# A change to a kernel

A Trainium2 kernel in Tile. Each change is traced through the code before it is run; then its result is given, and at the end why.

## The inputs

From the reference program:

~~~python
kernel_name = 'mk_sandwich_d2_jaxref_r8_0720e9'
~~~

The reference program's inputs, by name, type and shape:

~~~text
L0_attn_h: float32 [2, 512, 256]
L0_attn_wq: float32 [2048, 256]
L0_attn_bq: float32 [2048]
L0_attn_wk: float32 [2048, 256]
L0_attn_bk: float32 [2048]
L0_attn_wv: float32 [2048, 256]
L0_attn_bv: float32 [2048]
L0_attn_wo: float32 [256, 2048]
L0_attn_bo: float32 [256]
L0_attn_ln_g: float32 [256]
L0_attn_ln_b: float32 [256]
L0_ffn_gate_W_packed: int32 [2048, 128]
L0_ffn_gate_scales: float32 [2048, 8]
L0_ffn_up_W_packed: int32 [2048, 128]
L0_ffn_up_scales: float32 [2048, 8]
L0_ffn_down_W_packed: int32 [256, 1024]
L0_ffn_down_scales: float32 [256, 64]
L1_attn_W_qkv: float32 [768, 256]
L1_attn_W_out: float32 [256, 256]
L1_ffn_lut: float32 [16]
L1_ffn_gate_idx: int32 [688, 256]
L1_ffn_up_idx: int32 [688, 256]
L1_ffn_down_idx: int32 [256, 688]
~~~

## The kernel

This version passes the check below. Parts that the changes do not touch are left out, as marked.

~~~python
import math
from collections import deque
from contextlib import ExitStack
import concourse.bass as bass
import concourse.tile as tile
from concourse import mybir
from concourse._compat import with_exitstack
from concourse.masks import make_identity
F32 = mybir.dt.float32
I32 = mybir.dt.int32
F8 = mybir.dt.float8e4
U8 = mybir.dt.uint8
SIGN = 0x80808080 - (1 << 32)
REST3 = 0x1C1C1C1C
AF = mybir.ActivationFunctionType
ALU = mybir.AluOpType
P = 128
B = 2
S = 512
D = 256
NT = S // P
NK = D // P
NH = 16
HG = 2
NG = NH // HG
DK = 128
MLP = 2048
UNIT = 512
NU = MLP // UNIT
HT = 2
TU = HT * P
NUNIT = B * NT // HT
TURNED = [P, 4, NK, HT, 32]
INTER = 688
NO = -(-INTER // P)
EPS = 1e-5
EPS_LIN = 1e-9
NEG = -1e30
WARM = 9
REST = INTER - (NO - 1) * P
class Times:
    def __init__(self):
        self.seen = {}
        self.floor = {}
    @staticmethod
    def part(ap):
        size = ap.free_nbytes() // ap.free_size()
        lo = ap.offset % ap.ap[0][0]
        hi = lo + sum((n - 1) * step for step, n in tuple(ap.ap)[1:]) + 1
        return ap.name, lo * size, hi * size
    @staticmethod
    def on_chip(a):
        return hasattr(a, "rearrange") and hasattr(a, "space") and bass.MemoryType.DRAM not in str(a.space)
    def written(self, *aps):
        last = 0.0
        for ap in aps:
            name, lo, hi = self.part(ap)
            for a, b, end, write, _ in self.seen.get(name, ()):
                if write and a < hi and lo < b:
                    last = max(last, end)
        return last
    def start(self, who, outs, ins):
        at = 0.0
        for ap in (*outs, *ins):
            name, lo, hi = self.part(ap)
            at = max(at, self.floor.get(name, 0.0))
            for a, b, end, write, by in self.seen.get(name, ()):
                if by != who and a < hi and lo < b and (write or any(ap is o for o in outs)):
                    at = max(at, end + 0.12)
        return at
    def add(self, who, end, outs, ins):
        for aps, write in ((outs, True), (ins, False)):
            for ap in aps:
                name, lo, hi = self.part(ap)
                seen = self.seen.setdefault(name, [])
                seen.append((lo, hi, end, write, who))
                if len(seen) > 64:
                    del seen[:32]
    def end(self, name):
        return max((e for _, _, e, _, _ in self.seen.get(name, ())), default=0.0)
class Engine:
    def __init__(self, who, engine, times):
        self.who, self.engine, self.times = who, engine, times
        self.busy, self.fills, self.filling, self.table = 0.0, deque(), False, None
        self.spans = deque(maxlen=8)
        self.other = None
    def cost(self, name, n, more, psum):
        if self.who == "DVE":
            if n <= 4:
                return 0.15
            return {
                "tensor_scalar": 0.17 + n / (960 if psum else 1950),
                "copy_predicated": 0.19 + n / 960,
                "scalar_tensor_tensor": 0.2 + n / 940,
# ... lines 95 to 97 left out
                "transpose": 0.06 + n / 1000,
            }.get(name, 0.15 + n / 960)
        if self.who == "ACT":
            func = more.get("func")
            table = {AF.Exp: 1, AF.Gelu_apprx_tanh: 2, AF.Silu: 3}.get(func, self.table)
            load = 1.28 if table != self.table else 0.0
            self.table = table
            return load + 0.2 + n / 1000 + 0.1 * ("accum_out" in more)
        if n <= 4:
            return 0.57 if more.get("pow") else 0.25
        return 0.05 + n / 420
    def fill(self, until):
        self.filling = True
        while self.fills:
            us, reads, write = self.fills[0]
            if self.busy + us > until or (reads is not None and self.times.written(reads) > self.busy):
                break
            self.fills.popleft()
            write()
        self.filling = False
    def flush(self):
        self.filling = True
        while self.fills:
            self.fills.popleft()[2]()
        self.filling = False
    def __getattr__(self, name):
        write = getattr(self.engine, name)
        def written(*args, **more):
            out = args[0] if args else more["out"]
            outs = [a for a in (out, more.get("accum_out")) if Times.on_chip(a)]
            ins = [
                a
                for a in (*args[1:], *(a for k, a in more.items() if k not in ("out", "accum_out")))
                if Times.on_chip(a)
            ]
            start = self.times.start(self.who, outs, ins)
            if name == "dma_start":
                self.busy = max(self.busy, start) + (0.8 if len(outs) + len(ins) == 2 else 0.45)
                self.times.add("DMA", self.busy + 3.4, outs, ins)
                return write(*args, **more)
            if self.fills and not self.filling:
                self.fill(start - 0.1)
            start = max(start, self.busy)
            psum = any("PS" in str(a.space) for a in (*outs, *ins))
            if self.other and not psum and name in Engine.HELD:
                for a, b in self.other.spans:
                    if a <= start < b:
                        start = b
            kind = dict(more)
            if name == "activation":
                kind["func"] = args[2]
            if ALU.pow in args:
                kind["pow"] = True
            n = max(math.prod(a.shape[1:]) for a in (*outs, *ins))
            self.busy = start + self.cost(name, n, kind, psum)
            self.spans.append((start, self.busy))
            self.times.add(self.who, self.busy, outs, ins)
            return write(*args, **more)
        return written
    HELD = ("tensor_scalar", "tensor_tensor", "scalar_tensor_tensor", "copy_predicated", "tensor_mul", "tensor_add")
# ... lines 158 to 183 left out
):
    nc = tc.nc
    ctx.enter_context(tc.manual_schedule())
    const = ctx.enter_context(tc.tile_pool(name="const", bufs=1))
    acts = ctx.enter_context(tc.tile_pool(name="acts", bufs=4))
    small = ctx.enter_context(tc.tile_pool(name="small", bufs=6))
    fw = ctx.enter_context(tc.tile_pool(name="fw", bufs=1))
    w1 = ctx.enter_context(tc.tile_pool(name="w1", bufs=1))
    fh = ctx.enter_context(tc.tile_pool(name="fh", bufs=2))
    psum = ctx.enter_context(tc.tile_pool(name="psum", bufs=2, space=bass.MemoryType.PSUM))
    times = Times()
    vector, scalar = Engine("DVE", nc.vector, times), Engine("ACT", nc.scalar, times)
    pool, sync = Engine("POOL", nc.gpsimd, times), Engine("SP", nc.sync, times)
    vector.other = pool
    banks = {}
    def bank(tag):
        tile = psum.tile([P, 512], F32, tag=tag, name=f"ps_{tag}")
        used = banks.setdefault(tag, deque(maxlen=2))
        if len(used) == 2:
            times.floor[tile.name] = times.end(used[0])
        used.append(tile.name)
        return tile
    now = [0.0]
    chains = []
    behind = deque()
    def begin(chain, delay=0.0):
        chains.append([now[0] + delay, chain])
    def poll():
        while True:
            due = [c for c in chains if c[0] <= now[0]]
            if not due:
                return
            c = min(due, key=lambda c: c[0])
            wait = next(c[1], None)
            if wait is None:
                chains.remove(c)
            else:
                c[0] = now[0] + wait
    def catch_up():
        if behind:
            behind.popleft()()
    def finish_chains():
        while chains:
            now[0] = max(now[0], min(c[0] for c in chains))
            poll()
    def matmul(out, lhsT, rhs, start, stop, **more):
        nc.tensor.matmul(out, lhsT=lhsT, rhs=rhs, start=start, stop=stop, **more)
        now[0] = max(now[0], times.start("PE", [out], [lhsT, rhs]))
        now[0] += (math.prod(rhs.shape[1:]) / 0.6 + 5) / 1e3
        times.add("PE", now[0], [out], [lhsT, rhs])
    def transpose(out, in_):
        nc.tensor.transpose(out, in_, ident)
        now[0] = max(now[0], times.start("PE", [out], [in_])) + 0.11
        times.add("PE", now[0], [out], [in_])
    def until(*aps):
        return max(0.0, times.written(*aps) - now[0])
    x0 = [const.tile([P, NT, D], F32, name=f"x0_{b}") for b in range(B)]
    cols_sb = const.tile([P, 3 * NH + 2 * NK], F32, name="cols_sb")
    for t in range(NT):
        sync.dma_start(out=x0[0][:, t, :], in_=x[0][t * P : (t + 1) * P, :])
    sync.dma_start(out=cols_sb, in_=cols)
    cos_sb = const.tile([P, S], F32, name="cos_sb")
    sin_sb = const.tile([P, S], F32, name="sin_sb")
    bo_sb = const.tile([P, D], F32, name="bo_sb")
    lut_sb = const.tile([P, 16], F32, name="lut_sb")
    def col(kind, i):
        at = {"q": 0, "k": NH, "v": 2 * NH, "g": 3 * NH, "b": 3 * NH + NK}[kind] + i
        return cols_sb[:, at : at + 1]
    FULL = NO - 1
    wg = w1.tile([P, NK, FULL * P + 64 + REST], F32, name="wg")
    wu = w1.tile([P, NK, FULL * P], F32, name="wu")
    wd = w1.tile([P, NO, D], F32, name="wd")
    differ = const.tile([P, 8], I32, name="differ")
    mhalf = const.tile([P, NT], F32, name="mhalf")
    pool.memset(wu[:, 1, :P], 1.0)
    pool.memset(mhalf, -0.5)
    scalar.activation(small.tile([P, 1], F32, tag="ve", name="early"), mhalf[:, :1], AF.Identity)
    ident = const.tile([P, P], F32, name="ident")
    make_identity(nc, ident)
    mask = const.tile([P, S], F32, name="mask")
    def half(t, u):
        return t[:, HT * (u % 2) : HT * (u % 2) + HT, :]
    xs = [half(x0[u // 2], u) for u in range(NUNIT)]
    def chunk(t, kc):
        return t[:, :, kc].rearrange("p a j t -> p j a t")
    def stats(y, eps):
        st = small.tile([P, 6], F32, tag="st", name="st")
        mv = small.tile([P, 2], F32, tag="mv", name="mv")
        vector.bn_stats(st, y)
        vector.bn_aggr(mv, st)
        ve = small.tile([P, 1], F32, tag="ve", name="ve")
        pool.tensor_scalar(ve, mv[:, 1:2], eps, None, ALU.add)
        rstd = small.tile([P, 1], F32, tag="rstd", name="rstd")
        pool.tensor_tensor(rstd, ve, mhalf[:, :1], ALU.pow)
        shift = small.tile([P, 1], F32, tag="shift", name="shift")
        pool.tensor_scalar(shift, mv[:, 0:1], rstd, -1.0, ALU.mult, ALU.mult)
        return rstd, shift
    def add_scaled(x, y, rstd):
        vector.scalar_tensor_tensor(x, y, rstd, x, ALU.mult, ALU.add)
    def norms(u, y, stage, to, eps=EPS, strided=False):
        x = [xs[u][:, j, :] for j in range(HT)]
        first = [stats(t, eps) for t in y]
        second = []
        for j in range(HT):
            yield until(first[j][0])
            add_scaled(x[j], y[j], first[j][0])
            second.append(stats(x[j], EPS))
        n = acts.tile([P, HT, D], F32, tag="ln", name=f"ln{stage}_{u}")
        by_blocks = (u, stage) != (NUNIT - 1, 3)
        for j in range(HT):
            rstd, shift = second[j]
            yield until(rstd, shift)
            to_n, from_x = n[:, j, :], x[j]
            if not by_blocks:
                to_n = to_n.rearrange("p (k f c) -> p k f c", k=NK, c=4)
                from_x = from_x.rearrange(
                    "p (c f k) -> p k f c" if strided else "p (k c f) -> p k f c", k=NK, c=4
                )
            elif strided:
                to_n = to_n.rearrange("p (k m) -> p k m", k=NK)
                from_x = from_x.rearrange("p (m k) -> p k m", k=NK)
            scalar.activation(to_n, from_x, AF.Identity, bias=shift, scale=rstd)
        yield until(n)
        if by_blocks:
            tr = acts.tile([P, 4, NK, HT, 32], F32, tag="ln", name=f"tr{stage}_{u}")
            for j in range(HT):
                vector.transpose(
                    tr[:, :, :, j, :], n[:, j, :].rearrange("p (k c f) -> p c k f", k=NK, c=4)
                )
            for a in range(4):
                sync.dma_start(
                    out=to[:, a].rearrange("p k j t -> p (k j t)"),
                    in_=tr[32 * a : 32 * a + 32].rearrange("f c k j t -> f c (k j t)"),
                )
        else:
            pt = bank("t")
            for kc in range(NK):
                for j in range(HT):
                    transpose(
                        pt[:, kc * TU + j * P : kc * TU + (j + 1) * P],
                        n[:, j, kc * P : (kc + 1) * P],
                    )
            for kc in range(NK):
                scalar.copy(
                    to[:, :, kc].rearrange("p a j t -> p j a t"),
                    pt[:, kc * TU : (kc + 1) * TU].rearrange("p (j a t) -> p j a t", j=HT, a=4),
                )
        for j in range(HT):
            scalar.activation(x[j], x[j], AF.Identity, bias=first[j][1])
        yield until(to)
    terms = deque()
    def look_up_in(scratch, pieces):
        n = [to.shape[-1] for _, to in pieces]
        ix = [scratch[:, 3 + j % 2, : n[j]].bitcast(I32) for j in range(len(pieces))]
        def fetch(j):
            if j < len(pieces):
                sync.dma_start(out=ix[j], in_=pieces[j][0])
        fetch(0)
        def term(j, i):
            if i == 2:
                fetch(j + 1)
            to = pieces[j][1]
            e = to if i == 0 else scratch[:, i % 3, : n[j]]
            vector.tensor_scalar(
                e, ix[j], float(i), lut_sb[:, i : i + 1], ALU.is_equal, ALU.mult
            )
            if i:
                pool.tensor_add(to, to, e)
        terms.extend(lambda j=j, i=i: term(j, i) for j in range(len(pieces)) for i in range(16))
    def select_in(scratch, pieces):
        n = [to.shape[-1] for _, to in pieces]
        ix = [scratch[j % 2][:, : n[j]].bitcast(I32) for j in range(len(pieces))]
        words = lut_sb.bitcast(I32)
        def fetch(j):
            if j < len(pieces):
                sync.dma_start(out=ix[j], in_=pieces[j][0])
        def piece(j):
            to = pieces[j][1].bitcast(I32)
            m0, m1, m2, *s = (t[:, : n[j]].bitcast(I32) for t in scratch[2:])
            m3 = ix[j]
            def mask(m, bit):
                return lambda: vector.tensor_scalar(m, ix[j], 1 << bit, None, ALU.bitwise_and)
            def pair(t, i):
                return lambda: vector.tensor_scalar(
                    t,
                    m0,
                    differ[:, i : i + 1],
                    words[:, 2 * i : 2 * i + 1],
                    ALU.bitwise_and,
                    ALU.bitwise_xor,
                )
            def pick(t, m, other):
                return lambda: vector.copy_predicated(t, m, other)
            def first():
                fetch(j + 1)
                vector.tensor_scalar(
                    m0, ix[j], 31, 31, ALU.logical_shift_left, ALU.arith_shift_right
                )
            steps = [
                first, mask(m1, 1), pair(to, 0), pair(s[0], 1), pick(to, m1, s[0]),
                mask(m2, 2), pair(s[0], 2), pair(s[1], 3), pick(s[0], m1, s[1]), pick(to, m2, s[0]),
                mask(m3, 3), pair(s[0], 4), pair(s[1], 5), pick(s[0], m1, s[1]),
                pair(s[1], 6), pair(s[2], 7), pick(s[1], m1, s[2]), pick(s[0], m2, s[1]),
                pick(to, m3, s[0]),
# ... lines 388 to 390 left out
            return [
                (one if i in picks else two, None if i else ix[j], step) for i, step in enumerate(steps)
            ]
        fetch(0)
        for j in range(len(pieces)):
            vector.fills.extend(piece(j))
    def look_up(n):
        for _ in range(min(n, len(terms))):
            terms.popleft()()
    wg_u, wu_u, wd_u = [], [], []
    xT1 = [None] * NUNIT
    with ExitStack() as at:
        wp = at.enter_context(tc.tile_pool(name="wp", bufs=2))
        vp = at.enter_context(tc.tile_pool(name="vp", bufs=2))
        qk = at.enter_context(tc.tile_pool(name="qk", bufs=2))
        pr = at.enter_context(tc.tile_pool(name="pr", bufs=2))
        ac = at.enter_context(tc.tile_pool(name="ac", bufs=1))
        dq = at.enter_context(tc.tile_pool(name="dq", bufs=1))
        wts = {}
        def load(name, gg, part=None):
            if gg >= B * NG:
                return
            src = {"q": wq, "k": wk, "v": wv, "o": wo}[name]
            if not part:
                shape = {"o": [P, HG, D], "v": [P, NK, HG * DK]}.get(name, [P, HG, NK, DK])
                wts[name, gg] = wp.tile(shape, F32, tag=f"w{name}", name=f"w{name}_{gg}")
            if part is None:
                sync.dma_start(out=wts[name, gg], in_=src[gg % NG])
            else:
                sync.dma_start(out=wts[name, gg][:, part], in_=src[gg % NG][:, part])
        first, second = slice(0, TU), slice(TU, S)
        load("q", 0, 0)
        sync.dma_start(out=sin_sb[:, first], in_=sin[:, first])
        load("k", 0, 0)
        sync.dma_start(out=cos_sb[:, first], in_=cos[:, first])
        sync.dma_start(out=sin_sb[:, second], in_=sin[:, second])
        sync.dma_start(out=cos_sb[:, second], in_=cos[:, second])
        load("v", 0)
        load("q", 0, 1)
        load("k", 0, 1)
        load("v", 1)
        sync.dma_start(out=lut_sb, in_=lut.to_broadcast([P, 16]))
        load("q", 1)
        load("k", 1)
        load("o", 0)
        sync.dma_start(out=bo_sb, in_=bo.to_broadcast([P, D]))
        sync.dma_start(out=x0[1], in_=x[1].rearrange("(t p) d -> p t d", p=P))
        warm = bank("o")
        def warm_up(n):
            for _ in range(n):
                nc.tensor.matmul(warm[:, :P], lhsT=wu[:, 1, :P], rhs=wu[:, 1, :P], start=True, stop=True)
        warm_up(WARM)
        xTv = [ac.tile([P, NK, S], F32, name=f"xTv_{b}") for b in range(B)]
        xT0 = [
            ac.tile([P, NK, S] if b == 0 else [P, 4, NK, NT, 32], F32, name=f"xT0_{b}") for b in range(B)
        ]
        acc = ac.tile([P, NT, D], F32, name="h")
        turned = ac.tile([P, 4, 13, 32], F32, name="turned")
        pool.memset(mask, 0.0)
        vector.memset(turned, 0.0)
        holder = [None]
        def first_norms(b, wait):
            n = [
                acts.tile([P, HT, D], F32, tag="ln", name=f"n0_{b}_{j}") for j in range(NT // HT)
            ]
            st = small.tile([P, NT, 6], F32, tag="st0", name="st0", bufs=2)
            mv = small.tile([P, NT, 2], F32, tag="mv0", name="mv0", bufs=2)
            ve = small.tile([P, 2, NT], F32, tag="ve0", name="ve0", bufs=2)
            rstd = small.tile([P, 2, NT], F32, tag="rstd0", name="rstd0", bufs=2)
            shift = small.tile([P, 2, NT], F32, tag="shift0", name="shift0", bufs=2)
            def factors(k, ts, scale, more):
                vector.tensor_scalar(
                    ve[:, k, ts], mv[:, ts, 1], scale, more, ALU.mult, ALU.add
                )
                pool.tensor_tensor(rstd[:, k, ts], ve[:, k, ts], mhalf[:, ts], ALU.pow)
            def shifted(k, ts):
                vector.scalar_tensor_tensor(
                    shift[:, k, ts], mv[:, ts, 0], -1.0, rstd[:, k, ts], ALU.mult, ALU.mult
                )
            def norm(k, t, to):
                scalar.activation(
                    to,
                    x0[b][:, t, :],
                    AF.Identity,
                    bias=shift[:, k, t : t + 1],
                    scale=rstd[:, k, t : t + 1],
                )
            def finished(t):
                shifted(0, slice(t, t + 1))
                norm(0, t, n[t // HT][:, t % HT, :])
            def statistics(t):
                vector.bn_stats(st[:, t, :], x0[b][:, t, :])
            def variance(t):
                vector.bn_aggr(mv[:, t, :], st[:, t, :])
            def factor(t):
                factors(0, slice(t, t + 1), 1.0 + EPS, EPS * EPS)
            def spread(t):
                return (
                    n[t // HT][:, t % HT, :].rearrange("p (k f c) -> p k f c", k=NK, c=4),
                    x0[b][:, t, :].rearrange("p (k c f) -> p k f c", k=NK, c=4),
                )
            def centred(t):
                to, x = spread(t)
                vector.tensor_scalar(
                    to,
                    x,
                    mv[:, t, 0:1],
                    rstd[:, 0, t : t + 1],
                    ALU.subtract,
                    ALU.mult,
                )
            def turn(pt, kc, t):
                transpose(pt, n[t // HT][:, t % HT, kc * P : (kc + 1) * P])
            def affine(engine, to, pt, kc):
                if engine is scalar:
                    scalar.activation(to, pt, AF.Identity, bias=col("b", kc), scale=col("g", kc))
                else:
                    vector.tensor_scalar(to, pt, col("g", kc), col("b", kc), ALU.mult, ALU.add)
            if wait:
# ... lines 510 to 533 left out
                for kc in range(NK):
                    x = xT0[b][:, :, kc].rearrange("p a j t -> p a (j t)")
                    affine(scalar, x, x, kc)
                    yield wait
            else:
                minus = wu[:, 0, :P]
                scalar.mul(minus, ident, -1.0)
                def diagonal(t):
                    scalar.activation(
                        wu[:, 0, (t + 1) * P : (t + 2) * P],
                        minus,
                        AF.Identity,
                        scale=rstd[:, 0, t : t + 1],
                    )
# ... lines 548 to 553 left out
                for t in range(HT):
                    diagonal(t)
                quarters = [[bank(tag) for _ in range(NK)] for tag in "ts"]
                for t in range(HT):
                    for kc in range(NK):
                        matmul(
                            quarters[0][kc][:, t * P : (t + 1) * P],
                            n[0][:, t, kc * P : (kc + 1) * P],
                            wu[:, 0, (t + 1) * P : (t + 2) * P],
                            True,
                            True,
                        )
                centred(2)
# ... lines 567 to 580 left out
            for kc in range(NK):
                (scalar.copy if kc or wait else pool.tensor_copy)(
                    xTv[b][:, kc, :].rearrange("p (t a j) -> p t j a", t=NT, j=4),
                    xT0[b][:, kc, :].rearrange("p (t j a) -> p t j a", t=NT, j=4)
                    if b == 0
                    else xT0[b][:, :, kc].rearrange("p j t a -> p t j a"),
                )
            yield 30.0
            while holder[0] is not None:
                yield 4.0
            holder[0] = b
            every = slice(0, NT)
            factors(1, every, 1.0, EPS)
            yield 2.0
# ... lines 595 to 602 left out
        def dequantised(packed, scales, u, name, w):
            cs = slice(u * UNIT, (u + 1) * UNIT)
            pk = dq.tile([P, UNIT], I32, tag="pk", name=f"pk_{name}{u}")
            sync.dma_start(out=pk, in_=packed[:, cs])
            sc = dq.tile([P, UNIT], F32, tag="sc", name=f"sc_{name}{u}")
            if name == "d":
                sync.dma_start(
                    out=sc, in_=scales[:, cs].unsqueeze(1).to_broadcast([8, P // 8, UNIT])
                )
            else:
                for half in range(2):
                    sync.dma_start(
                        out=sc[64 * half : 64 * half + 64],
                        in_=scales[4 * half : 4 * half + 4, cs]
                        .unsqueeze(0)
                        .to_broadcast([P // 8, 4, UNIT]),
                    )
            p8 = dq.tile([P, UNIT], U8, tag="p8", name="p8")
            c8 = dq.tile([P, 2, UNIT], U8, tag="c8", name="c8")
            t8 = dq.tile([P, UNIT], U8, tag="t8", name="t8")
# ... lines 623 to 638 left out
            def values():
                vector.scalar_tensor_tensor(
                    w,
                    c8.bitcast(F8),
                    64.0,
                    sc.unsqueeze(1).to_broadcast([P, 2, UNIT]),
                    ALU.mult,
                    ALU.mult,
                )
            behind.extend([lambda: scalar.copy(p8, pk), bits, values])
        jobs = deque()
        for u in range(NU):
            for src, sc, name, to in ((gate_p, gate_s, "g", wg_u), (up_p, up_s, "u", wu_u)):
                w = fw.tile([P, 2, UNIT], F32, name=f"w{name}{u}")
                jobs.append((src, sc, u, name, w))
                to.append(w)
        for u in range(NU):
            w = fw.tile([P, 2, UNIT], F32, name=f"wd{u}")
            jobs.append((down_p, down_s, u, "d", w))
            wd_u.append(w)
        scratch = fh.tile([P, 5, wg.shape[-1]], F32, tag="hT", name="scratch", bufs=1)
        look_up_in(scratch, [(gate_i[:, kc, :], wg[:, kc, :]) for kc in range(NK)])
        words = lut_sb.bitcast(I32).rearrange("p (i j) -> p i j", j=2)
        p_at = [0, 128, 384, 768]
        scale = 1.0 / math.sqrt(DK)
        NS = B * NH
        qT, kT, vs, pT, ps_p, yb = {}, {}, {}, {}, {}, {}
        sums, rs = {}, {}
        def inverted(i):
            rs[i] = small.tile([P, NT], F32, tag="rs", name="rs")
            vector.reciprocal(rs[i], sums[i])
        def project(*args):
            for _ in projection(*args):
                pass
        def projection(kind, i, tag="mm"):
# ... lines 674 to 677 left out
            a = qk.tile([P, S], F32, tag="ra", name="ra")
            r = qk.tile([P, S], F32, tag="rr", name="rr")
            to = qk.tile([P, S], F32, tag=f"T{kind}", name=f"{kind}T")
            lo, hi = slice(0, 64), slice(64, 128)
            for cs in [slice(0, TU), slice(TU, S)] if i == 0 else [slice(0, S)]:
                ps = bank(tag)
                for kc in range(NK):
                    matmul(
                        ps[:, cs],
                        w[:, hh, kc, :],
                        chunk(xT0[b], kc) if b else xT0[b][:, kc, cs],
                        kc == 0,
                        kc == NK - 1,
                    )
                yield
                def by_scalar():
                    scalar.activation(a[:, cs], ps[:, cs], AF.Identity, bias=bias)
                    pool.tensor_mul(a[:, cs], a[:, cs], cos_sb[:, cs])
                first_half = i == 0 and cs.start == 0
                if i and (kind == "k") == (i > 1):
                    by_scalar()
                elif not first_half:
                    vector.scalar_tensor_tensor(
                        a[:, cs], ps[:, cs], bias, cos_sb[:, cs], ALU.add, ALU.mult
                    )
                vector.scalar_tensor_tensor(
                    r[lo, cs], ps[hi, cs], bias[hi], sin_sb[hi, cs], ALU.add, ALU.mult
                )
                vector.scalar_tensor_tensor(
                    r[hi, cs], ps[lo, cs], bias[lo], sin_sb[lo, cs], ALU.add, ALU.mult
                )
                if first_half:
                    by_scalar()
            if (kind, i) == ("k", 1):
                inverted(0)
            (pool if i > 1 or kind == "q" else vector).tensor_add(to, a, r)
            (qT if kind == "q" else kT)[i] = to
        def values(gg, pair, tag="mm"):
            b = gg // NG
            if pair == 0:
                vs[gg] = vp.tile([P, NT, HG * DK], F32, tag="v", name=f"v_{gg}")
            ps = bank(tag)
            for j in range(2):
                t = 2 * pair + j
                for kc in range(NK):
                    matmul(
                        ps[:, j * TU : (j + 1) * TU],
                        xTv[b][:, kc, t * P : (t + 1) * P],
                        wts["v", gg][:, kc, :],
                        kc == 0,
                        kc == NK - 1,
                    )
            scalar.copy(vs[gg][:, 2 * pair : 2 * pair + 2, :].rearrange("p t d -> p (t d)"), ps)
        def scores(i, it, ps):
            p, mn = ps_p[i]
            n = (it + 1) * P
            vector.tensor_tensor_reduce(
                out=p[:, p_at[it] : p_at[it] + n],
                in0=ps,
                in1=mask[:, S - n :],
                scale=-scale,
                scalar=3e38,
                op0=ALU.add,
                op1=ALU.min,
                accum_out=mn[:, it : it + 1],
            )
        def score_matmul(i, it, ps):
            n = (it + 1) * P
            matmul(ps, qT[i][:, it * P : n], kT[i][:, :n], True, True)
        def exps(i, it):
            p, mn = ps_p[i]
            pi = p[:, p_at[it] : p_at[it] + (it + 1) * P]
            scalar.activation(
                pi,
                pi,
                AF.Exp,
                bias=mn[:, it : it + 1],
                scale=-1.0,
                accum_out=sums[i][:, it : it + 1],
            )
        def turned_p(i):
            p, _ = ps_p.pop(i)
            for it in reversed(range(NT)):
                n = it + 1
                vector.transpose(
                    turned[:, :, 3 * it : 3 * it + n, :].rearrange("p j t b -> p t j b"),
                    p[:, p_at[it] : p_at[it] + n * P].rearrange("p (t j a) -> p t j a", t=n, j=4),
                )
            pT[i] = pr.tile([P, 4, 13, 32], F32, tag="pT", name="pT", bufs=1)
            for j in range(4):
                sync.dma_start(
                    out=pT[i][:, j].rearrange("p t b -> p (t b)"),
                    in_=turned[32 * j : 32 * j + 32].rearrange("a j t b -> a j (t b)"),
                )
        oT = {}
        def attended(i):
            gg, hh = divmod(i, HG)
            po = bank("t")
            for jt in range(NT):
                matmul(
                    po[:, jt * P :],
                    vs[gg][:, jt, hh * DK : (hh + 1) * DK],
                    pT[i][:, :, 4 * jt : 10 + jt : 3, :].rearrange("p i t b -> p t i b"),
                    jt == 0,
                    jt == NT - 1,
                )
            oT[i] = vp.tile([P, S], F32, tag="oT", name="oT")
            scalar.activation(oT[i], po, AF.Identity, bias=col("v", i % NH))
        def projected_out(i):
            b, h = divmod(i, NH)
            gg, hh = divmod(i, HG)
            if h == 0:
                yb[b] = [bank("o") for _ in range(NT // 2)]
            for t in range(NT):
                matmul(
# ... lines 793 to 796 left out
                    h == NH - 1,
                    skip_group_check=True,
                )
        def attention_sums(b):
            for t2 in range(NT // 2):
                h = acc[:, 2 * t2 : 2 * t2 + 2, :].rearrange("p t d -> p (t d)")
                vector.tensor_add(h, h, yb[b][t2])
        def after_attention(b):
            yield 0.5
            for u in (2 * b, 2 * b + 1):
                xT1[u] = late.get("lw", acts).tile(
                    TURNED, F32, tag="xT1", name=f"xT1_{u}", bufs=2
                )
                y = [half(acc, u)[:, j, :] for j in range(HT)]
                yield from norms(u, y, 1, xT1[u], strided=True)
            holder[0] = None
        hT1 = {}
        def ffn_hidden(u):
            if u % 2 == 0:
                hT1[u] = fh.tile([P, MLP // P, TU], F32, tag="hT", name=f"hT_{u}", bufs=1)
            else:
                hT1[u] = late["lw"].tile([P, MLP // P, TU], F32, tag="hTb", name=f"hT_{u}")
            nc_u = UNIT // P
            for c2 in range(0, MLP // P, 2):
                pg, pu = bank("mm"), bank("s")
                for ps, ws in ((pg, wg_u), (pu, wu_u)):
                    if ps is pu:
                        yield
                    for j in range(2):
                        q, r = divmod(c2 + j, nc_u)
                        for kc in range(NK):
                            matmul(
                                ps[:, j * TU : (j + 1) * TU],
                                ws[q][:, kc, r * P : (r + 1) * P],
                                chunk(xT1[u], kc),
# ... lines 832 to 834 left out
                ge = fh.tile([P, 2 * TU], F32, tag="ge", name="ge")
# ... lines 836 to 840 left out
        def ffn_out(u):
            po = bank("o")
            for t in range(HT):
                for c in range(MLP // P):
# ... lines 845 to 856 left out
        def after_ffn(u, po):
            xT2[u] = late["lp"].tile(TURNED, F32, tag="xT2", name=f"xT2_{u}", bufs=1)
            yield from norms(u, [po[:, j * D : (j + 1) * D] for j in range(HT)], 2, xT2[u])
            yield from linear_attention(u)
        xT2, late = {}, {}
        def slot(i):
# ... lines 863 to 879 left out
            if i == NH + 1:
                flat = [
                    [t.rearrange("p k c -> p (k c)") for t in (up_i, wu)],
                    [t[0].rearrange("p k s -> p (k s)") for t in (xT0, xTv)],
                ]
                parts = [[t[:, at : at + TU] for at in range(0, t.shape[-1], TU)] for t in flat[1]]
                select_in(
                    parts[0] + parts[1],
                    [tuple(t[:, at : at + TU] for t in flat[0]) for at in range(0, NK * FULL * P, TU)],
                )
            now_in, done = i < NS, not (jobs or behind)
            if now_in:
                ps_p[i] = (
                    pr.tile([P, 1280], F32, tag="p", name="p"),
                    small.tile([P, NT], F32, tag="mn", name="mn"),
                )
                sums[i] = small.tile([P, NT], F32, tag="sm", name="sm")
                s3 = bank("s")
                score_matmul(i, 3, s3)
                scores(i, 3, s3)
                s2 = bank("s")
                score_matmul(i, 2, s2[:, :384])
                score_matmul(i, 0, s2[:, 384:])
                scores(i, 2, s2[:, :384])
                exps(i, 3)
                scores(i, 0, s2[:, 384:])
                s1 = bank("t")
                score_matmul(i, 1, s1[:, :256])
                scores(i, 1, s1[:, :256])
# ... lines 909 to 912 left out
            if i < NS - 2:
                look_up(i > 0)
            else:
                assert not terms
            for kind in "qk":
# ... lines 918 to 928 left out
            if now_in:
                p, _ = ps_p[i]
                for it in reversed(range(NT)):
                    pi = p[:, p_at[it] : p_at[it] + (it + 1) * P]
                    scalar.mul(pi, pi, rs[i][:, it : it + 1])
            if 2 <= i < NS + 2:
                projected_out(i - 2)
# ... lines 936 to 938 left out
                values(1, 1, "t")
            if i in (1, 2):
                ahead = projection("q", i + 2)
                next(ahead)
            if 1 <= i < NS + 1:
                attended(i - 1)
            if i == 0:
                values(1, 0)
            if now_in:
                turned_p(i)
            if i in (1, 2):
                next(ahead, None)
            poll()
            if i < NS - HG:
                if i > 1:
                    values(i // 2 + 1, odd)
            elif i <= NS:
                next(main)
                next(main)
            poll()
            if i < NS - 2:
                look_up(done)
            catch_up()
        pair = projection("q", 0), projection("k", 0, "o")
        next(pair[0])
        begin(first, next(first))
        pool.affine_select(
            out=mask,
            in_=mask,
            compare_op=ALU.is_ge,
            fill=NEG,
            base=S - P,
            pattern=[[-1, S]],
            channel_multiplier=1,
        )
        next(pair[1])
        for step in (*pair, *pair):
            next(step, None)
        values(0, 0, "t")
        project("q", 1, "o")
        begin(first_norms(1, 1.0), 45.0)
        main = ffn_hidden(0)
        for i in range(NS + 2):
            slot(i)
        attention_sums(1)
        begin(after_attention(1))
    lw = late["lw"] = ctx.enter_context(tc.tile_pool(name="lw", bufs=1))
    lp = late["lp"] = ctx.enter_context(tc.tile_pool(name="lp", bufs=2))
    gp = ctx.enter_context(tc.tile_pool(name="gp", bufs=2))
    ones = lw.tile([P, TU], F32, name="ones")
    pool.memset(ones, 1.0)
    wqkv_sb = lw.tile([P, NK, 3 * D], F32, name="wqkv_sb")
    sync.dma_start(out=wqkv_sb, in_=wqkv)
    wout_sb = lw.tile([P, NK, D], F32, name="wout_sb")
    sync.dma_start(out=wout_sb, in_=wout)
    carry = {}
    scratch = lw.tile([P, 8, 2 * D], F32, name="scratch2")
    vector.flush()
    select_in(
        [scratch[:, j] for j in range(8)],
        [
            tuple(t[:, o : o + 2, :].rearrange("p o d -> p (o d)") for t in (down_i, wd))
            for o in range(0, NO, 2)
        ],
    )
    def linear_attention(u):
        def flat(t):
            return t.rearrange("p k t -> p (k t)")
        def project(part, tag):
            ps = bank(tag)
            for ch in range(NK):
                for kc in range(NK):
                    matmul(
                        ps[:, ch * TU : (ch + 1) * TU],
                        wqkv_sb[:, kc, part * D + ch * P : part * D + (ch + 1) * P],
                        chunk(xT2[u], kc),
                        kc == 0,
                        kc == NK - 1,
                    )
            return ps
        def of(name, bufs=1):
            return lp.tile([P, NK, TU], F32, tag=name, name=f"{name}_{u}", bufs=bufs)
        k, q, v, ek, eq = of("k"), of("q"), of("v"), of("ek"), of("eq")
        last = u == NUNIT - 1
        for part, e, f in ((1, ek, k), (0, eq, q)):
            ps = project(part, "mm")
            scalar.activation(flat(e), ps, AF.Relu, scale=-1.0)
            scalar.activation(flat(f), ps, AF.Relu)
            if last:
                scalar.activation(e, e, AF.Exp, scale=-1.0)
                vector.tensor_scalar(e, e, -1.0, 1.0, ALU.add, ALU.add)
                pool.tensor_add(f, f, e)
            else:
                yield until(f)
        ps = project(2, "s")
        scalar.copy(flat(v), ps)
        if not last:
            for e in (ek, eq):
# ... lines 1037 to 1043 left out
        def running_sum(to, of_):
            for ch in range(NK):
                before = carry[to is kvs, u - 1][:, ch, TU - 1 :] if u % 2 else 0.0
                vector.tensor_tensor_scan(
                    to[:, ch, :], ones, of_[:, ch, :], before, ALU.mult, ALU.add
                )
            carry[to is kvs, u] = to
# ... lines 1051 to 1060 left out
        for ch in range(NK):
            for t in range(HT):
                part = ch, slice(t * P, (t + 1) * P)
                vector.reciprocal(den[:, *part], den[:, *part])
                pool.tensor_mul(lT[:, *part], v[:, *part], den[:, *part])
                yield 0.3
        yield until(lT)
        po = bank("t" if last else "o")
        for t in range(HT):
            for ch in range(NK):
# ... lines 1071 to 1078 left out
        t = gp.tile(TURNED, F32, tag="xT3", name=f"xT3_{u}", bufs=4)
# ... lines 1080 to 1082 left out
    hT2 = [lw.tile([P, NO, TU], F32, name=f"hT2_{j}") for j in range(2)]
    for t in hT2:
        pool.memset(t[:, FULL, :], 0.0)
    def silu_hidden(u):
        hT = hT2[u % 2]
        def product(ps, at, w, cols):
            for kc in range(NK):
                matmul(
                    ps[: cols.stop - cols.start, at : at + TU],
                    w[:, kc, cols],
                    chunk(xT3[u], kc),
                    kc == 0,
                    kc == NK - 1,
                )
        for o in range(0, NO, 2):
            pg, pu = bank("mm"), bank("s")
            for j in range(2):
                at = j * TU
                if o + j < FULL:
                    product(pg, at, wg, slice((o + j) * P, (o + j + 1) * P))
                    yield
                    product(pu, at, wu, slice((o + j) * P, (o + j + 1) * P))
                    if j == 0:
                        yield
                else:
                    product(pg, at, wg, slice(FULL * P, FULL * P + 64 + REST))
            si = gp.tile([P, 2 * TU], F32, tag="si", name="si")
            if o + 1 < FULL:
                scalar.activation(si, pg, AF.Silu)
                vector.tensor_mul(hT[:, o : o + 2, :].rearrange("p c t -> p (c t)"), si, pu)
            else:
                scalar.activation(si[:, :TU], pg[:, :TU], AF.Silu)
                vector.tensor_mul(hT[:, o, :], si[:, :TU], pu[:, :TU])
# ... lines 1116 to 1120 left out
    def silu_out(u):
        for t in range(HT):
            po = bank("o")[:, :D]
            last = (u, t) == (NUNIT - 1, HT - 1)
            for cs in [slice(0, P), slice(P, D)] if last else [slice(0, D)]:
                for o in range(NO):
                    matmul(
                        po[:, cs],
                        hT2[u % 2][:, o, t * P : (t + 1) * P],
                        wd[:, o, cs],
                        o == 0,
                        o == NO - 1,
                    )
                    if o % 2 and (o + 1 < NO or cs.stop < D):
                        yield
            begin(written(u, t, po))
            yield
    def written(u, j, y):
        x = xs[u][:, j, :]
        row = ((u % 2) * HT + j) * P
        to = out[u // 2][row : row + P]
# ... lines 1142 to 1148 left out
        st = small.tile([P, 2, 6], F32, tag="st", name="st_last")
        mv = small.tile([P, 2], F32, tag="mv", name="mv_last")
# ... lines 1151 to 1153 left out
        ve = small.tile([P, 1], F32, tag="ve", name="ve_last")
        vector.tensor_scalar(ve, mv[:, 1:2], EPS, None, ALU.add)
        rstd = small.tile([P, 1], F32, tag="rstd", name="rstd_last")
        pool.tensor_tensor(rstd, ve, mhalf[:, :1], ALU.pow)
        centred = acts.tile([P, HT, D], F32, tag="ln", name="centred")[:, 0, :]
# ... lines 1159 to 1161 left out
    def run(work, steps=99):
        for _, _ in zip(range(steps), work):
            poll()
# ... lines 1165 to 1173 left out
    for u in range(NUNIT):
        while u not in xT3:
            now[0] = max(now[0], min(c[0] for c in chains))
            poll()
        run(hidden or silu_hidden(u))
        hidden = silu_hidden(u + 1) if u + 1 in xT3 else None
        if hidden:
            run(hidden, 4)
        run(silu_out(u))
    finish_chains()
def _layout(i):
# ... lines 1185 to 1187 left out
    def by_group(w):
        return w.reshape(NG, HG * DK, NK, 4, 32).transpose(0, 4, 3, 2, 1).reshape(NG, P, NK, HG * DK)
    def by_head_chunk(w):
        return w.reshape(NG, HG, DK, NK, 4, 32).transpose(0, 5, 4, 1, 3, 2).reshape(NG, P, HG, NK, DK)
    def by_head(v):
        return v.reshape(-1, P).T
    def by_parity(w):
        return w.reshape(MLP // 256, P, 2, -1).transpose(3, 0, 2, 1).reshape(-1, MLP)
    def contracted(w):
        return w.reshape(w.shape[0], -1, P).transpose(2, 1, 0)
    def turned(w):
        return w.reshape(4, 32, -1).transpose(1, 0, 2).reshape(w.shape)
    def by_half(s):
        return s.reshape(4, 2, -1).transpose(1, 0, 2).reshape(s.shape)
    theta = (1.0 / 10000.0 ** (np.arange(0, DK, 2, dtype=np.float32) / np.float32(DK))).astype(np.float32)
    freqs = np.arange(S, dtype=np.float32)[None, :] * theta[:, None]
# ... lines 1204 to 1238 left out
def kernel(**inputs):
    import concourse.bacc as bacc
    from concourse.bass_utils import run_bass_kernel_spmd
    nc = bacc.Bacc("TRN2", target_bir_lowering=False, num_devices=1)
    arrays, args = {}, {}
    for name, a in _layout(inputs).items():
        arrays[f"in_{name}"] = a
        args[name] = nc.dram_tensor(
            f"in_{name}", a.shape, mybir.dt.from_np(a.dtype), kind="ExternalInput"
        ).ap()
    args["out"] = nc.dram_tensor("out_0", (B, S, D), F32, kind="ExternalOutput").ap()
# ... lines 1250 to 1254 left out
~~~

## The check

Each version is built for the chip and then run in the instruction-level simulator with its race detector on. The run must end, and the outputs must be finite and agree with the reference within bounds. A version can fail by a data race, a semaphore race, a deadlock, NaN or inf, wrong values, a read of memory that it has not written, or a refusal by the build. The simulator fills memory that was never written with NaN and refuses most reads of bytes that still belong to an earlier tile. Tile gives a tile its slot at its first write; tiles of one tag take their slots in the order in which the code first writes them, while other ready work may be reordered; a deadlock over slots is found when the kernel is built.

## Change 1, to the kernel above

~~~diff
--- before.py
+++ after.py
@@ -15,6 +15,7 @@
 AF = mybir.ActivationFunctionType
 ALU = mybir.AluOpType
 P = 128
+HALF = P // 2
 B = 2
 S = 512
 D = 256
@@ -36,7 +37,6 @@
 EPS = 1e-5
 EPS_LIN = 1e-9
 NEG = -1e30
-WARM = 9
 REST = INTER - (NO - 1) * P
 class Times:
     def __init__(self):
@@ -226,10 +226,15 @@
         while chains:
             now[0] = max(now[0], min(c[0] for c in chains))
             poll()
+    halved = [False]
     def matmul(out, lhsT, rhs, start, stop, **more):
-        nc.tensor.matmul(out, lhsT=lhsT, rhs=rhs, start=start, stop=stop, **more)
+        m = lhsT.shape[-1]
+        step = HALF if halved[0] else P
+        for at in range(0, m, step):
+            part = slice(at, min(at + step, m))
+            nc.tensor.matmul(out[part], lhsT=lhsT[:, part], rhs=rhs, start=start, stop=stop, **more)
         now[0] = max(now[0], times.start("PE", [out], [lhsT, rhs]))
-        now[0] += (math.prod(rhs.shape[1:]) / 0.6 + 5) / 1e3
+        now[0] += (math.prod(rhs.shape[1:]) / (1.2 if m == HALF else 0.6) + 5) / 1e3
         times.add("PE", now[0], [out], [lhsT, rhs])
     def transpose(out, in_):
         nc.tensor.transpose(out, in_, ident)
@@ -316,6 +321,7 @@
                     in_=tr[32 * a : 32 * a + 32].rearrange("f c k j t -> f c (k j t)"),
                 )
         else:
+            halved[0] = False
             pt = bank("t")
             for kc in range(NK):
                 for j in range(HT):
@@ -435,11 +441,18 @@
         load("o", 0)
         sync.dma_start(out=bo_sb, in_=bo.to_broadcast([P, D]))
         sync.dma_start(out=x0[1], in_=x[1].rearrange("(t p) d -> p t d", p=P))
-        warm = bank("o")
-        def warm_up(n):
-            for _ in range(n):
-                nc.tensor.matmul(warm[:, :P], lhsT=wu[:, 1, :P], rhs=wu[:, 1, :P], start=True, stop=True)
-        warm_up(WARM)
+        for tag, part in (("o", 4 * P), ("s", P + HALF), ("s", P + HALF), ("t", P), ("t", P)):
+            warm = bank(tag)
+            end = {"t": 2 * P}.get(tag, S)
+            for at in range(end - part, end, P):
+                cs = slice(at, min(at + P, end))
+                nc.tensor.matmul(
+                    warm[:, cs],
+                    lhsT=wu[:, 1, :P],
+                    rhs=wu[:, 1, : cs.stop - cs.start],
+                    start=True,
+                    stop=True,
+                )
         xTv = [ac.tile([P, NK, S], F32, name=f"xTv_{b}") for b in range(B)]
         xT0 = [
             ac.tile([P, NK, S] if b == 0 else [P, 4, NK, NT, 32], F32, name=f"xT0_{b}") for b in range(B)
@@ -742,8 +755,9 @@
                 accum_out=mn[:, it : it + 1],
             )
         def score_matmul(i, it, ps):
-            n = (it + 1) * P
-            matmul(ps, qT[i][:, it * P : n], kT[i][:, :n], True, True)
+            for q0 in (0, HALF):
+                n = it * P + q0 + HALF
+                matmul(ps[q0 : q0 + HALF, :n], qT[i][:, n - HALF : n], kT[i][:, :n], True, True)
         def exps(i, it):
             p, mn = ps_p[i]
             pi = p[:, p_at[it] : p_at[it] + (it + 1) * P]
@@ -971,6 +985,7 @@
             pattern=[[-1, S]],
             channel_multiplier=1,
         )
+        halved[0] = True
         next(pair[1])
         for step in (*pair, *pair):
             next(step, None)
~~~

### Trace

1. Diff in order.
   - `HALF = 64` is added and `WARM` removed.
   - `matmul` gains a split of `lhsT` columns and output partitions into 64s while `halved[0]` is set. Its time estimate changes too.
   - `norms` clears the flag before `pt = bank("t")` on the last unit.
   - The nine warm matmuls on one "o" tile become ten, on one "o", two "s" and two "t" tiles.
   - `score_matmul` issues two 64-row matmuls, each over a shorter key range.
   - `halved[0] = True` is set before `next(pair[1])`.

2. Names. Is `WARM` or `warm_up` still used? Both printed uses are in the removed block. `HALF` is defined at module level, and `halved` just before `matmul`, inside the kernel function. `norms` mutates the list element, so no rebinding arises. The names resolve as far as the printed lines show.

3. Split geometry. With m = 128 the parts are 0:64 and 64:128; `out[part]` selects PSUM partitions by dim 0. The last gate block has 64 + REST = 64 + 48 = 112 columns, giving 0:64 and 64:112. Output starts of 0 and 64 are legal column-tile starts in the Trainium skill (TensorE: Matmul & The Clock Gate). `lhsT[:, part]` needs a two-dimensional view: `w[:, hh, kc, :]`, `xTv[b][:, kc, ...]`, `vs[gg][:, jt, ...]` and `hT2[..][:, o, ...]` all are. The operands of `projected_out` and `ffn_out` are partly left out.

4. Accumulation. Can one half's `start` clear the other's bits? The Trainium skill (PSUM — Partial Sum Buffer) states that the zero region is one bank times the 32-partition quadrants written. Half 0 covers quadrants 0 and 1, half 1 covers 2 and 3. For kc = 0 each half starts its own quadrants; kc = 1 adds to them. Groups stay separate. In `projected_out` the start expression is left out; each half repeats the same flag on its own quadrants, so the split adds no crossing. Concurrent column tiles may share a bank, as the same page says; the row tile does not change, since K stays 128. This closes.

5. Warm tiles. "o": `end` = 512, part 512, writes 0:512 in four pieces. "s": part 192, starts 320, pieces 320:448 and 448:512. "t": `end` = 256, part 128, piece 128:256. Every piece has rhs width `cs.stop - cs.start`, at most 128, matching the output. `wu[:, 1, :P]` was memset to 1.0 before, so each sum is a finite 128. Two tiles each of "s" and "t" touch both slots. PSUM space is unchanged: tags mm, s, t, o at two banks make eight.

6. Score writes, by hand.
   - it = 3: q0 = 0 gives n = 448, rows 0:64, columns 0:448, lhsT columns 384:448. q0 = 64 gives n = 512, rows 64:128, columns 0:512.
   - it = 2: rows 0:64 get 0:320, rows 64:128 get 0:384.
   - it = 1: rows 0:64 get 0:192, rows 64:128 get 0:256.
   - it = 0 into `s2[:, 384:]`: rows 0:64 get local columns 0:64, so bank columns 384:448; rows 64:128 get all 128.

   So rows 0:64 lack a 64-column strip each time: s3 448:512, s2 320:384 and 448:512, s1 192:256.

7. Are the strips read? `scores` passes `in0=ps`, whole, with `n = (it + 1) * P`: `out=p[:, p_at[it] : p_at[it] + n]`. All 128 partitions and all n columns are read, including rows 0:64 of the strip. So the vector engine reads PSUM bytes that this tile did not write. `score_matmul` is the printed writer for `s3`, and no memset of it is printed between `s3 = bank("s")` and `scores(i, 3, s3)`.

8. Would the values be harmful? The mask has base S - P = 384 and keeps column c when 384 - c + p >= 0. For it = 3 and p = 63 the last kept column is 447; columns 448:512 get -1e30. A finite stale entry therefore gives about +1e30 times `scale` after the negative factor, is not the minimum, and exponentiates to 0. The value is arithmetically harmless whenever finite. The first stale entries are the 128s of step 5, whose ranges 320:512 and 128:256 cover every strip. Later ones are still these 128s or come from later TensorE results in these banks, also finite. NaN and wrong values are closed by the mask and these writes.

9. Who owns the strip's bytes? At the first slot `s3` is a new "s" tile, taking the slot of an earlier "s" tile: after the two warm tiles come the quarter tiles, and in between perhaps others. The writes that made the strip finite went through those earlier handles. Tile gives `s3` its slot at its first write, the q0 = 0 matmul over 0:448 on rows 0:64; the second half covers only rows 64:128. Rows 0:64, columns 448:512 are written under the name `s3` by nothing. The check's rule is not only about NaN: it refuses most reads of bytes that still belong to an earlier tile. The warm writes cure the never-written case but not this one, because `bank` calls `psum.tile` anew each time.

10. Order of the stale read. Is it a race as well? The old tile's PE writes precede the `s3` matmuls, and the Trainium skill (PSUM page) says matmuls complete in program order. The vector read waits for the `s3` matmuls, so the old writes are finished. No race follows.

11. Time estimate. `now` changes only the order of issued chains through `poll`, with Tile's dependencies still tracked. A stale estimate cannot remove a wait. Lines left out in `slot` and `written` hide part of that order and are not judged.

12. Weighing. The split, bank clearing, widths and mask arithmetic all close. What remains is certain on every schedule: `scores(i, 3, s3)` at i = 0 reads rows 0:64, columns 448:512, last written through another tile of tag "s". By the stated rule the run should stop there. The doubt is whether ownership is judged by byte or by whole slot; if by slot, the warm writes suffice and the kernel should pass. The forecast is a refused stale read at the first score tile.

Verdict before the run: it reads memory that it has not written, or goes out of bounds (chance of passing: 40 in 100).

### Result

The version read memory that it had not written, or went out of bounds.

~~~text
RuntimeError: Attempt to read data for psum tensor ps_s_307 (id: 16) accessed memory that's potentially conflicting with
  - ps_s_151 (line 200, id: 2)
~~~

## Trying a fix

Steps 7 and 9 found it: `ps_s_307` is the score tile being read, and `ps_s_151`, made at line 200, still owns bytes there. `scores` must write the skipped strip through its own tile; doing so there covers all four widths and keeps the shortened matmuls.

~~~diff
--- before.py
+++ after.py
@@ -745,4 +745,5 @@
             p, mn = ps_p[i]
             n = (it + 1) * P
+            nc.vector.memset(ps[:HALF, n - HALF : n], 0.0)
             vector.tensor_tensor_reduce(
                 out=p[:, p_at[it] : p_at[it] + n],
~~~

Rows 0:64 of the last 64 columns become zeros of the same tile, and the mask's -1e30 removes them. Both matmuls into `s2` are issued before its first memset. Calling `nc.vector` directly leaves the estimated order of other work unchanged. The new risks are vector writes beside TensorE in one bank, which Tile orders, and a later fault hidden so far, such as a halved matmul's operand in left-out lines. These leave a good chance. Chance of passing: 82 in 100.

The patched version passed the check.

The pass confirms that zeros written through the score tile itself suffice. The patched version was not run on a chip. It cures the fault and keeps the shortened matmuls, at the cost of one extra vector memset per `scores` call, which `times` does not count. "Both matmuls into `s2`" is miscounted: two `score_matmul` calls issue four, all before the first memset. "`scores` must write" is too strict: full-width score matmuls, as before the change, also meet the rule, but they undo the narrowing. The warm "s" and "t" writes stay.

## Why change 1 failed

The check's rule decides: it refuses most reads of bytes that still belong to an earlier tile, a vector read like this one among them, however finite they are. Before the change each score matmul wrote the full rectangle that its reader takes. On a chip likely only the checker objects (not run): the mask adds -1e30 to every strip, so finite leftovers exponentiate to 0, and the Trainium skill (PSUM) has matmuls completing in program order. If so, the memset changes no output there.

The trace in hindsight. Step 9 decided it, with the geometry of steps 6 and 7, which recount correctly, as do the ten warm matmuls and the mask limit of 447.

Step 1 is false in "each over a shorter key range": for `q0` = 64 the range is still `(it + 1) * P`, as step 6 counts. Step 11 is too narrow in "changes only the order of issued chains through `poll`": `matmul` also passes `now[0]` to `times.add`, and those times steer `fill`, so the order of the vector engine's fills can change too.

Step 8 is false in "The first stale entries are the 128s": for tag "t", `quarters[0]` writes columns 0:256 of both tiles and `values(0, 0, "t")` follows, so `s1`'s strip 192:256 no longer holds 128s. Its finiteness conclusion does not depend on that. Its claim about later leftovers rests partly on left-out lines, as does step 4 on `projected_out`.

The result settles step 12's doubt: a partly rewritten slot still leaves the unwritten bytes with the earlier tile. The message alone does not say that the first score tile was the one refused.

To carry over. When a write to a tile is narrowed, for instance a matmul that skips masked columns, compare its written rows and columns with the reader's full slice; finite values written through an earlier tile of the slot do not satisfy the ownership check.
